# A change to a kernel

A Trainium2 kernel in raw Bass. Each change is traced through the code before it is run; then its result is given, and at the end why.

## The inputs

From the reference program:

~~~python
kernel_name = 'mk_vit_tower_postln_d1_tok_img768_r4_d61e68'
~~~

The reference program's inputs, by name, type and shape:

~~~text
x: float32 [64, 224, 224, 3]
L0_tok_W: float32 [192, 768]
L0_tok_b: float32 [192]
L0_tok_cls_token: float32 [1, 1, 192]
L0_tok_pos_embed: float32 [1, 197, 192]
L0_attn_w_in: float32 [768, 192]
L0_attn_w_conv: float32 [384, 1, 4]
L0_attn_w_xproj: float32 [33, 384]
L0_attn_w_dt: float32 [384, 1]
L0_attn_b_dt: float32 [384]
L0_attn_a_log: float32 [384, 16]
L0_attn_d_param: float32 [384]
L0_attn_w_out: float32 [192, 384]
L0_ffn_W_qkv: float32 [576, 192]
L0_ffn_b_qkv: float32 [576]
L0_ffn_W_gate: float32 [8, 192]
L0_ffn_b_gate: float32 [8]
L0_ffn_A: float32 [8, 16, 192]
L0_ffn_B_lora: float32 [8, 576, 16]
L0_ffn_W_proj: float32 [192, 192]
L0_ffn_b_proj: float32 [192]
~~~

## The kernel

This version passes the check below. Parts that the changes do not touch are left out, as marked.

~~~python
import concourse.bass as bass
from concourse import mybir
from contextlib import ExitStack
NB, SIDE, PATCH, CH = 64, 14, 16, 3
EMB, DIN, NST, NTAP = 192, 384, 16, 4
NEXP, RANK, ALPHA = 8, 16, 32
HEADS, HD = 12, 16
LTOK = SIDE * SIDE + 1
NPATCH = SIDE * SIDE
G = 2
NPAIR = NB // G
T = G * LTOK
TP = G * NPATCH
KP = CH * PATCH * PATCH // 128
DC = DIN // 128
ROWS = (LTOK + 1) // 2
NTILE = 2 * G
HSLOT = 32
HPC = 128 // HSLOT
HC = HEADS // HPC
QPC = 6
QC = HEADS // QPC
MROW = QPC * HD
PADW = 256
SCALE = float(HD) ** -0.5
EPS = 1e-5
LN_EXP_TABLES, SILU_TABLES = 6, 18
class Pair:
    def __init__(self, j, off):
        self.j, self.off = j, off
    def plus(self, d):
        return Pair(self.j, self.off + d)
    @property
    def parity(self):
        return self.off % 2
    def has(self, d):
        return self.j is not None or self.off + d >= 0
    def times(self, k, c):
        v = self.off * k + c
        return v if self.j is None else self.j * (2 * k) + v
class Order:
    def __init__(self, names):
        self.names = list(names)
        self.at = {n: k for k, n in enumerate(self.names)}
        assert len(self.at) == len(self.names)
        self.n = 0
    def step(self, name):
        assert self.names[self.n % len(self.names)] == name, (name, self.names[self.n % len(self.names)])
        self.n += 1
        return 1
    def count(self, pair, name):
        return pair.times(len(self.names), self.at[name] + 1)
def tower_kernel(nc, x, w_patch, pos, cls, b_patch, w_in, w_conv, w_proj_bc, w_proj_dt, w_dt, b_dt,
# ... lines 54 to 56 left out
    ALU = mybir.AluOpType
    ACT = mybir.ActivationFunctionType
    AX = mybir.AxisListType
    ctx = ExitStack()
    with ctx:
        def sb(name, shape, dt=fp32):
            return ctx.enter_context(nc.sbuf_tensor(name, shape, dt))
        def sem(name):
            return ctx.enter_context(nc.semaphore(name))
# ... lines 66 to 77 left out
        wout_sb = sb("wout_sb", [128, DC, EMB])
# ... lines 79 to 82 left out
        wo_sb = sb("wo_sb", [128, HC, EMB])
        res0_sb = sb("res0_sb", [128, EMB])
        res1_sb = sb("res1_sb", [128, EMB])
        resb_sb = sb("resb_sb", [128, EMB])
# ... lines 87 to 93 left out
        hT = [[sb(f"hT{m}_{b}", [128, G, LTOK]) for m in range(2)] for b in range(2)]
# ... lines 95 to 101 left out
        bc = [sb(f"bc{b}", [96, T], bf16) for b in range(2)]
        bcrest = sb("bcrest", [64, T])
        NA, NU = 2, 4
# ... lines 105 to 108 left out
        st = sb("st", [ROWS, NTILE, 6])
        mv = sb("mv", [ROWS, NTILE, 2])
        rs = sb("rs", [ROWS, NTILE])
        h1 = sb("h1", [ROWS, NTILE, PADW])
        h1T = [sb(f"h1T{m}", [128, T]) for m in range(2)]
# ... lines 114 to 116 left out
        aw = sb("aw", [128, T])
        km = sb("km", [128, HEADS, T])
# ... lines 119 to 121 left out
        pT = [sb(f"pT{k}", [ROWS, 2, HPC, LTOK]) for k in range(2)]
        wrank = pT[0][:].rearrange("p k h t -> p (k h t)")[:, 0:NTILE * 128]
        o = sb("o", [128, HC, T])
        rinv = y
        fin = h1[:, :, 0:EMB]
        eps_sb = sb("eps_sb", [ROWS, 1])
        PS = ctx.enter_context(nc.psum_tensor("PS", [128, 8, 512], fp32))
        BB, CB, AB, FB = 0, 2, 4, 7
        NBC, NAB = 2, 3
# ... lines 131 to 136 left out
        s_out = sem("s_out")
# ... lines 138 to 143 left out
        SMALL = 2.0 ** -6
# ... lines 145 to 165 left out
        a_done = Order(steps)
        groups = [(g, j) for g in range(G) for j in range(HC)]
        smax = [(g, qt, hp) for g in range(G) for qt in range(2) for hp in range(HEADS // 2)]
        uses = [("out0", "d", "norm1"), ("out1", "d", "norm3"), ("h1T0", "a", "h1T0"), ("h1T1", "a", "h1T1"),
                ("gate", "d", "gd"), ("down", "a", "down"), ("spread", "d", "aw"),
                ("v0", "a", "v1"), ("v1", "a", "v3")]
        for j in range(QC):
# ... lines 173 to 180 left out
                seq += [("pv", k - 1)]
        for s in seq:
            uses.append(("t%d%d%d" % s[1:], "a", "e%d%d%d" % s[1:]) if s[0] == "t" else (f"pv{s[1]}", "a", f"o{s[1]}"))
        uses += [(f"r{j}", "a", f"lr{j}") for j in range(HC)] + [("proj0", "d", "fin1"), ("proj1", "d", "fin3")]
        turn = {u[0]: k for k, u in enumerate(uses)}
        gated = sem("gated")
        z_done = Order(["yz"])
        attn_pe = sem("attn_pe")
        a_pe = Order([u[0] for u in uses])
        attn_act = sem("attn_act")
        a_act = Order(["ln0", "ln1", "h1T0", "h1T1", "ge", "down"]
                      + [f"v{t}" for t in range(NTILE)]
                      + [n for j in range(QC) for n in [f"k{j}{i}" for i in range(QPC)] + [f"q{j}"]]
                      + [("e%d%d%d" % s[1:]) if s[0] == "t" else f"o{s[1]}" for s in seq]
                      + [f"lr{j}" for j in range(HC)] + ["er", "ln2", "ln3"])
        attn_dve = sem("attn_dve")
        a_dve = Order([f"st{t}" for t in range(NTILE)] + [f"mv{t}" for t in range(NTILE)]
                      + [f"norm{t}" for t in range(NTILE)]
                      + ["gmx", "gd", "gs", "gr", "gp"]
                      + [f"{a}0" for a in ("gm", "ge", "gc", "gt", "go")] + ["gx"]
                      + [f"{a}1" for a in ("gm", "ge", "gc", "gt", "go")] + ["gu", "gw", "gwr", "aw"]
                      + [f"max{k}" for k in range(len(smax))] + [f"qm{j}" for j in range(QC)]
                      + ["on"] + [f"ft{t}" for t in range(NTILE)] + [f"fv{t}" for t in range(NTILE)]
                      + [f"fin{t}" for t in range(NTILE)])
        def apart(engine):
            engine.sem_inc(s_apart, 1)
        def bank(name):
            return AB + turn[name] % NAB
        def last_read(p, name):
            k = turn[name] - NAB
            if k < 0:
                if not p.has(-1):
                    return attn_act, None
                k = max(i for i in range(len(uses)) if i % NAB == turn[name] % NAB)
                p = p.plus(-1)
            _, who, what = uses[k]
            return (attn_act, a_act.count(p, what)) if who == "a" else (attn_dve, a_dve.count(p, what))
        def cols(tile):
            g, qt = tile // 2, tile % 2
            a = g * LTOK + qt * (LTOK - ROWS)
            return slice(a, a + ROWS)
        def flat(t):
            return t[:, :, :].rearrange("p c t -> p (c t)")
        def tok(h):
            return h[:, :, :].rearrange("p g t -> p (g t)")
        score_plan = [f"s{k}" for k in range(len(smax))]
        value_plan = [("t%d%d%d" % s[1:]) if s[0] == "t" else f"pv{s[1]}" for s in seq]
        FRONT = {"patch", "xz", "conv", "silu", "raw", "series", "bc", "log", "chosen"}
        TAIL = {"proj", "fin"}
        pe_plan = {0: ["patch0", "proj"], 1: ["out0", "out1"], 2: ["patch1", "h1T"], 3: ["gate", "xz0", "xz1"],
                   4: ["spread", "v", "k0"], 5: ["q0", "k1", "q1", "xz2"],
                   6: ["xz3"] + score_plan[:6] + ["xz4"], 7: score_plan[6:14] + ["xz5"], 8: score_plan[14:22],
                   9: score_plan[22:] + ["raw", "m"] + value_plan[:2],
                   10: value_plan[2:8], 11: ["bc"] + value_plan[8:14], 12: value_plan[14:20], 13: value_plan[20:26],
                   14: value_plan[26:], 15: ["r"]}
        act_plan = {1: ["fin"], 2: ["norm"], 3: ["h1T", "xz0"], 4: ["gate", "xz1", "v", "k0"],
                    5: ["q0", "k1", "q1", "xz2"], 6: ["xz3", "xz4"], 7: ["xz5"], 8: ["silu"],
                    9: ["raw"] + value_plan[:2], 10: value_plan[2:8], 11: value_plan[8:14], 12: ["log"] + value_plan[14:20],
                    13: value_plan[20:26], 14: value_plan[26:], 15: ["r"]}
        dve_plan = {0: ["yz"], 1.6: ["fin"], 2.6: ["patch0", "norm"], 3: ["patch1"], 4: ["gate", "conv0"], 4.6: ["aw"],
                    5.3: ["conv1"], 6.6: ["conv2"] + score_plan[:6], 7.6: score_plan[6:14], 8.6: score_plan[14:22],
                    9.6: score_plan[22:] + ["m"], 10.6: ["series"], 11.6: ["bc"], 13: ["chosen"], 15.6: ["r"]}
        pool_plan = {11: ["series"], 13: ["chosen"]}
        def works(plan, n, f, a, z):
            for w in plan.get(n, []):
                p = z if w in TAIL else f if w.rstrip("0123456789") in FRONT else a
                if p:
                    yield w, p
        def program(engine, loop, part):
            def it(j, i, f=True, s=True, a=True, z=True):
                part(Pair(j, i + 1) if f else None, Pair(j, i) if s else None,
                     Pair(j, i - 1) if a else None, Pair(j, i - 2) if z else None)
# ... lines 253 to 262 left out
        NLOADS = 31
        block = ctx.enter_context(nc.Block())
        @block.sync
        def _(sp):
# ... lines 267 to 280 left out
            def part(f, s, a, z):
                if f:
                    if f.has(-1):
                        sp.wait_ge(front_pe, f_pe.count(f.plus(-1), "patch1"))
                    src = x[f.off] if f.j is None else x[f.j * 2 + f.off]
                    sp.dma_start(xin[:], src).then_inc(s_x, 16)
                if z:
                    sp.wait_ge(attn_dve, a_dve.count(z, "fin3"))
                    dst = out[z.off] if z.j is None else out[z.j * 2 + z.off]
                    sp.dma_start(dst[:, 0:ROWS, :].rearrange("g t e -> t g e"),
                                 fin[:, 0:NTILE:2, :]).then_inc(s_out, 16)
                    sp.dma_start(dst[:, ROWS:LTOK, :].rearrange("g t e -> t g e"),
                                 fin[1:ROWS, 1:NTILE:2, :]).then_inc(s_out, 16)
            program(sp, None, part)
            sp.wait_ge(s_out, 32 * NPAIR)
        @block.gpsimd
        def _(pool):
            pool.wait_ge(s_setup2, 2)
            def add_state(p, n):
                if n == 0:
                    pool.wait_ge(skip_term, k_done.count(p, DC - 1))
                else:
                    pool.wait_ge(state_summed, n_done.count(p, n - 1))
                pool.wait_ge(c_applied, hc_done.count(p, n))
                nc.gpsimd.tensor_tensor(flat(yacc), flat(yacc), flat(state[n % NU]),
                                        ALU.add).then_inc(state_summed, n_done.step(n))
# ... lines 307 to 325 left out
            def part(f, s, a, z):
                for n in steps:
                    if s and n >= 1:
                        add_state(s, n - 1)
                    for w, p in works(pool_plan, n, f, a, z):
                        front(p, w)
                if s:
                    add_state(s, NST - 1)
            program(pool, None, part)
        @block.scalar
        def _(act):
            act.wait_ge(s_load, 16 * NLOADS)
            def tables(number):
                nc.scalar.add_instruction(mybir.InstLoadActFuncSet(
                    name=nc.get_next_instruction_name(), engine=mybir.EngineType.Activation,
                    act_func_set_id=number, ins=[], outs=[]))
# ... lines 342 to 357 left out
            def skip(p):
                if p.has(-1):
                    act.wait_ge(gated, z_done.count(p.plus(-1), "yz"))
                for c in range(DC):
                    nc.scalar.activation(yacc[:, c, :], xs[p.parity][:, c, :], ACT.Copy,
                                         scale=d_sb[:, c:c + 1]).then_inc(skip_term, k_done.step(c))
            def front(f, what):
# ... lines 365 to 387 left out
                if what == "raw":
# ... lines 389 to 395 left out
                    for c in range(DC):
                        nc.scalar.activation(cv[:, c, :], fbank, ACT.Relu, scale=wdt_sb[:, c:c + 1],
                                                        bias=bdt_sb[:, c:c + 1]).then_inc(front_act, f_act.step(f"relu{c}"))
                    act.wait_ge(front_act, f_act.count(f, f"abs{DC - 1}"))
                    nc.scalar.activation(flat(ex), flat(ex), ACT.Exp, scale=-1.0).then_inc(front_act, f_act.step("ep"))
                if what == "log":
                    act.wait_ge(front_pool, f_pool.count(f, "small"))
                    nc.scalar.activation(flat(dtx[f.parity]), flat(ex), ACT.Ln, bias=1.0).then_inc(front_act, f_act.step("lp"))
            def attn(a, what):
                if what in ("norm", "fin"):
                    act.wait_ge(attn_dve, a_dve.count(a, f"mv{NTILE - 1}" if what == "norm" else f"fv{NTILE - 1}"))
                    n0, n1 = ("ln0", "ln1") if what == "norm" else ("ln2", "ln3")
                    nc.scalar.activation(rs[:], mv[:, :, 1], ACT.Ln, bias=eps_sb[:]).then_inc(attn_act, a_act.step(n0))
                    act.wait_ge(attn_act, a_act.count(a, n0))
                    nc.scalar.activation(rs[:], rs[:], ACT.Exp, scale=-0.5).then_inc(attn_act, a_act.step(n1))
                if what == "h1T":
                    for m in range(2):
                        act.wait_ge(attn_pe, a_pe.count(a, f"h1T{m}"))
                        if m == 0:
                            if a.has(-1):
                                act.wait_ge(attn_pe, a_pe.count(a.plus(-1), "proj1"))
                        nc.scalar.activation(h1T[m][:], PS[:, bank(f"h1T{m}"), 0:T], ACT.Copy).then_inc(attn_act, a_act.step(f"h1T{m}"))
                if what == "gate":
                    act.wait_ge(attn_dve, a_dve.count(a, "gd"))
                    nc.scalar.activation(gk[0][:], gk[0][:], ACT.Exp).then_inc(attn_act, a_act.step("ge"))
                    act.wait_ge(attn_pe, a_pe.count(a, "down"))
                    nc.scalar.activation(ad[:], PS[:, bank("down"), 0:T], ACT.Copy).then_inc(attn_act, a_act.step("down"))
                if what == "v":
                    for t in range(NTILE):
# ... lines 425 to 435 left out
                if what[0] == "q" and len(what) == 2:
                    j = int(what[1])
                    act.wait_ge(attn_pe, a_pe.count(a, what))
                    nc.scalar.activation(q[:, j, :], PS[:, bank(what), 0:T], ACT.Copy).then_inc(attn_act, a_act.step(what))
                if what[0] == "t":
                    k, kt, hp = (int(c) for c in what[1:])
                    act.wait_ge(attn_pe, a_pe.count(a, what))
                    if k >= 2:
                        act.wait_ge(attn_pe, a_pe.count(a, f"pv{k - 2}"))
                    else:
                        if a.has(-1):
                            act.wait_ge(attn_pe, a_pe.count(a.plus(-1), f"pv{len(groups) + k - 2}"))
                    nc.scalar.activation(
                        pT[k % 2][:, kt, 2 * hp:2 * hp + 2, :].rearrange("p h t -> p (h t)"),
                        PS[0:ROWS, bank(what), 0:T], ACT.Exp, scale=SCALE).then_inc(attn_act, a_act.step("e" + what[1:]))
                if what[:2] == "pv":
                    k = int(what[2])
                    g, j = groups[k]
                    act.wait_ge(attn_pe, a_pe.count(a, what))
                    if k == 0:
                        if a.has(-1):
                            act.wait_ge(attn_pe, a_pe.count(a.plus(-1), "proj1"))
                    nc.scalar.activation(o[:, j, g * LTOK:(g + 1) * LTOK], PS[:, bank(what), 0:LTOK],
                                                    ACT.Copy).then_inc(attn_act, a_act.step(f"o{k}"))
                if what == "r":
                    for j in range(HC):
                        act.wait_ge(attn_pe, a_pe.count(a, f"r{j}"))
                        nc.scalar.activation(rinv[:, j, :], PS[:, bank(f"r{j}"), 0:T], ACT.Ln).then_inc(attn_act, a_act.step(f"lr{j}"))
                    act.wait_ge(attn_act, a_act.count(a, f"lr{HC - 1}"))
                    nc.scalar.activation(flat(rinv), flat(rinv), ACT.Exp, scale=-1.0).then_inc(attn_act, a_act.step("er"))
            act.wait_ge(s_setup2, 2)
            def part(f, s, a, z):
                if s:
                    decay(s, 0)
                for n in steps:
                    if s and n + 1 < NST:
                        decay(s, n + 1)
                    if s and n == 1:
                        skip(s)
                    for w, p in works(act_plan, n, f, a, z):
                        (front if p is f else attn)(p, w)
            program(act, None, part)
        @block.vector
        def _(dve):
            TT, TS, STT = nc.vector.tensor_tensor, nc.vector.tensor_scalar, nc.vector.scalar_tensor_tensor
# ... lines 481 to 506 left out
            def term(p, n):
                if n == 0:
                    dve.wait_ge(front_pool, f_pool.count(p, "dtx"))
                dve.wait_ge(b_broadcast, b_done.count(p, n))
                if n >= NU:
                    dve.wait_ge(state_summed, n_done.count(p, n - NU))
                else:
                    if p.has(-1):
                        dve.wait_ge(state_summed, n_done.count(p.plus(-1), NST + n - NU))
                bb = PS[:, BB + n % NBC:BB + n % NBC + 1, 0:T].to_broadcast([128, DC, T])
                TT(state[n % NU][:], dtx[p.parity][:], bb, ALU.mult).then_inc(input_term, u_done.step(n))
            def times_c(p, n):
                dve.wait_ge(c_broadcast, c_done.count(p, n))
                dve.wait_ge(scanned, h_done.count(p, n))
                cb = PS[:, CB + n % NBC:CB + n % NBC + 1, 0:T].to_broadcast([128, DC, T])
                TT(state[n % NU][:], state[n % NU][:], cb, ALU.mult).then_inc(c_applied, hc_done.step(n))
            def scan(p, n):
                dve.wait_ge(decayed, a_done.count(p, n))
                dve.wait_ge(input_term, u_done.count(p, n))
                nc.vector.tensor_tensor_scan(
                    flat(state[n % NU]), abar[n % NA][:].rearrange("p c g t -> p (c g t)"), flat(state[n % NU]),
                    0.0, ALU.mult, ALU.add).then_inc(scanned, h_done.step(n))
            def front(f, what):
# ... lines 530 to 568 left out
                if what == "chosen":
                    dve.wait_ge(front_act, f_act.count(f, "lp"))
                    TS(flat(ex), flat(ex), -SMALL, 0.0, ALU.add, ALU.max).then_inc(front_dve, f_dve.step("large"))
                    dve.wait_ge(front_dve, f_dve.count(f, "large"))
                    apart(dve)
                    nc.vector.copy_predicated(flat(dt[b]), flat(ex).bitcast(mybir.dt.uint32), flat(dtx[b])).then_inc(front_dve, f_dve.step("chosen"))
            def attn(a, what):
                b = a.parity
                V = nc.vector
                def norm(names, source, dest):
                    s, m, w, ready, act_name = names
                    for t in range(NTILE):
                        if t % 2 == 0:
                            dve.wait_ge(attn_pe, a_pe.count(a, f"{ready}{t // 2}"))
                        V.bn_stats(st[:, t, :], source(t)).then_inc(attn_dve, a_dve.step(f"{s}{t}"))
                    dve.wait_ge(attn_dve, a_dve.count(a, f"{s}{NTILE - 1}"))
                    apart(dve)
                    for t in range(NTILE):
                        V.bn_aggr(mv[:, t, :], st[:, t, :]).then_inc(attn_dve, a_dve.step(f"{m}{t}"))
                    dve.wait_ge(attn_act, a_act.count(a, act_name))
                    for t in range(NTILE):
                        dve.wait_ge(attn_dve, a_dve.count(a, f"{m}{t}"))
                        TS(dest(t), source(t), mv[:, t, 0:1], rs[:, t:t + 1], ALU.subtract, ALU.mult).then_inc(attn_dve, a_dve.step(f"{w}{t}"))
                if what == "yz":
                    dve.wait_ge(state_summed, n_done.count(a, NST - 1))
                    if a.has(-1):
                        dve.wait_ge(attn_dve, a_dve.count(a.plus(-1), "on"))
                    TT(flat(y), flat(yacc), flat(sz[b]), ALU.mult).then_inc(gated, z_done.step("yz"))
                if what == "norm":
                    if a.j is not None or a.off > 0:
                        dve.wait_ge(s_out, a.times(32, 0))
                    norm(("st", "mv", "norm", "out", "ln1"),
                         lambda t: PS[0:ROWS, bank(f"out{t // 2}"), (t % 2) * EMB:(t % 2 + 1) * EMB],
                         lambda t: h1[:, t, 0:EMB])
                if what == "gate":
                    lg = PS[0:ROWS, bank("gate"), 0:NTILE * NEXP].rearrange("p (t n) -> p t n", n=NEXP)
                    def wide(v):
                        return v[:].rearrange("p (t o) -> p t o", o=1).to_broadcast([ROWS, NTILE, NEXP])
# ... lines 607 to 642 left out
                if what[0] == "s" and what[1:].isdigit():
# ... lines 644 to 647 left out
                    V.reduce_max(
                        mpad[:, 2 * g + qt, 128 * j + MROW + i:128 * j + MROW + i + 2],
                        PS[0:ROWS, bank(what), 0:T].rearrange("p (h t) -> p h t", h=2), AX.X).then_inc(attn_dve, a_dve.step(f"max{k}"))
                if what == "m":
                    for j in range(QC):
                        dve.wait_ge(attn_pe, a_pe.count(a, f"m{j}"))
                        dve.wait_ge(attn_act, a_act.count(a, f"q{j}"))
                        TT(q[:, j, :], q[:, j, :], PS[:, bank(f"m{j}"), 0:T], ALU.add).then_inc(attn_dve, a_dve.step(f"qm{j}"))
                if what == "r":
                    dve.wait_ge(attn_act, a_act.count(a, "er"))
                    TT(flat(o), flat(o), flat(rinv), ALU.mult).then_inc(attn_dve, a_dve.step("on"))
                if what == "fin":
                    norm(("ft", "fv", "fin", "proj", "ln3"),
                         lambda t: PS[0:ROWS, bank(f"proj{t // 2}"), (t % 2) * EMB:(t % 2 + 1) * EMB],
                         lambda t: fin[:, t, :])
            def part(f, s, a, z):
                if s:
                    term(s, 0)
                for n in steps:
                    if s and n + 1 < NST:
                        term(s, n + 1)
                    for w, p in works(dve_plan, n, f, a, z):
                        (front if p is f else attn)(p, w)
                    if s and n >= 1:
                        times_c(s, n - 1)
                    for w, p in works(dve_plan, n + 0.3, f, a, z):
                        (front if p is f else attn)(p, w)
                    if s:
                        scan(s, n)
                    for w, p in works(dve_plan, n + 0.6, f, a, z):
                        (front if p is f else attn)(p, w)
                if s:
                    times_c(s, NST - 1)
            program(dve, None, part)
        @block.tensor
        def _(pe):
            MM = nc.tensor.matmul
            pe.wait_ge(s_setup2, 2)
            pe.wait_ge(s_setup, 2)
            def b_row(p, n):
                if n == 0:
                    pe.wait_ge(front_dve, f_dve.count(p, "split4"))
                if n >= NBC:
                    pe.wait_ge(input_term, u_done.count(p, n - NBC))
                elif p.has(-1):
                    pe.wait_ge(input_term, u_done.count(p.plus(-1), NST + n - NBC))
                MM(PS[:, BB + n % NBC, 0:T], sel_sb[:, n, :], bc[p.parity][:],
                   start=True, stop=True).then_inc(b_broadcast, b_done.step(n))
            def c_row(p, n):
                if n >= NBC:
                    pe.wait_ge(c_applied, hc_done.count(p, n - NBC))
                elif p.has(-1):
                    pe.wait_ge(c_applied, hc_done.count(p.plus(-1), NST + n - NBC))
                MM(PS[:, CB + n % NBC, 0:T], sel_sb[:, NST + n, :], bc[p.parity][:],
                   start=True, stop=True).then_inc(c_broadcast, c_done.step(n))
            def front(f, what):
# ... lines 704 to 726 left out
                if what in ("raw", "bc"):
                    pe.wait_ge(front_act, f_act.count(f, "xs" if what == "raw" else f"relu{DC - 1}"))
                    rows = 128 if what == "raw" else 96
                    for c in range(DC):
                        w = wraw_sb[:, c, :].to_broadcast([128, 128]) if what == "raw" else wbc_sb[:, c, :]
                        last = MM(PS[0:rows, FB, 0:T], w, xs[b][:, c, :], start=(c == 0), stop=(c == DC - 1))
                    last.then_inc(front_pe, f_pe.step(what))
            def attn(a, what):
                b = a.parity
                if what[:3] == "out" or what == "proj":
                    for k in ((int(what[3]),) if what != "proj" else (0, 1)):
                        name = f"{what[:3]}{k}" if what != "proj" else f"proj{k}"
                        reader, count = last_read(a, name)
                        if count is not None:
                            pe.wait_ge(reader, count)
                        if what == "proj":
                            pe.wait_ge(attn_dve, a_dve.count(a, "on"))
                            pairs = [(lambda c, j=j: o[:, j, c], wo_sb[:, j, :]) for j in range(HC)]
                            pairs += [(lambda c: h1T[0][:, c], res0_sb[:]), (lambda c: h1T[1][0:65, c], resb_sb[0:65, :])]
                        else:
                            pe.wait_ge(gated, z_done.count(a, "yz"))
                            pairs = [(lambda c, j=j: y[:, j, c], wout_sb[:, j, :]) for j in range(DC)]
                            pairs += [(lambda c: tok(hT[b][0])[:, c], res0_sb[:]),
                                      (lambda c: tok(hT[b][1])[0:65, c], res1_sb[0:65, :])]
                        for t in (2 * k, 2 * k + 1):
                            for i, (lhs, rhs) in enumerate(pairs):
                                last = MM(PS[0:ROWS, bank(name), (t % 2) * EMB:(t % 2 + 1) * EMB], lhs(cols(t)), rhs,
                                          start=(i == 0), stop=(i == len(pairs) - 1))
                        last.then_inc(attn_pe, a_pe.step(name))
                if what == "h1T":
                    for m in range(2):
                        reader, count = last_read(a, f"h1T{m}")
                        if count is not None:
                            pe.wait_ge(reader, count)
                        for t in range(NTILE):
                            pe.wait_ge(attn_dve, a_dve.count(a, f"norm{t}"))
                            last = nc.tensor.transpose(PS[:, bank(f"h1T{m}"), cols(t)], h1[:, t, 128 * m:128 * m + 128],
                                                       id_sb[0:ROWS, 0:ROWS])
# ... lines 765 to 866 left out
            def part(f, s, a, z):
                if s:
                    b_row(s, 0)
                    b_row(s, 1)
                for n in steps:
                    if s:
                        if n + 2 < NST:
                            b_row(s, n + 2)
                        c_row(s, n)
                    for w, p in works(pe_plan, n, f, a, z):
                        (front if p is f else attn)(p, w)
            program(pe, None, part)
_NAMES = ["x", "w_patch", "pos", "cls", "b_patch", "w_in", "w_conv", "w_proj_bc", "w_proj_dt", "w_dt", "b_dt",
# ... lines 880 to 883 left out
    def chunks(w, bias=None):
        k, n = w.shape
        kc = -(-k // 128)
        a = np.zeros((kc * 128, n), np.float32)
        a[:k] = w
        if bias is not None:
            a[k] = bias
        return np.ascontiguousarray(a.reshape(kc, 128, n).transpose(1, 0, 2))
# ... lines 892 to 911 left out
    def slots(w):
        a = np.zeros((w.shape[0], 2 * QC, 128), np.float32)
        a[:, :, :MROW] = w[:, :2 * EMB].reshape(w.shape[0], 2 * QC, MROW)
        return a
# ... lines 916 to 938 left out
    km = np.zeros((128, QPC), np.float32)
# ... lines 940 to 947 left out
def kernel(**inputs):
# ... lines 949 to 955 left out
    for name, a in laid.items():
        arrays[f"in_{name}_dram"] = a
        args.append(nc.dram_tensor(f"in_{name}_dram", a.shape, _mybir.dt.from_np(a.dtype), kind="ExternalInput").ap())
    args.append(nc.dram_tensor("out_0_dram", (NPAIR, G, LTOK, EMB), _mybir.dt.float32, kind="ExternalOutput").ap())
# ... lines 960 to 963 left out
~~~

## The check

Each version is built for the chip and then run in the instruction-level simulator with its race detector on. The run must end, and the outputs must be finite and agree with the reference within bounds. A version can fail by a data race, a semaphore race, a deadlock, NaN or inf, wrong values, a read of memory that it has not written, or a refusal by the build. The simulator fills memory that was never written with NaN and refuses most reads of bytes that still belong to an earlier tile.

## Change 1, to the kernel above

~~~diff
--- before.py
+++ after.py
@@ -35,6 +35,9 @@
         return self.off % 2
     def has(self, d):
         return self.j is not None or self.off + d >= 0
+    @property
+    def exists(self):
+        return self.j is not None or 0 <= self.off < NPAIR
     def times(self, k, c):
         v = self.off * k + c
         return v if self.j is None else self.j * (2 * k) + v
@@ -122,8 +125,8 @@
         pT = [sb(f"pT{k}", [ROWS, 2, HPC, LTOK]) for k in range(2)]
         wrank = pT[0][:].rearrange("p k h t -> p (k h t)")[:, 0:NTILE * 128]
         o = sb("o", [128, HC, T])
-        rinv = y
-        fin = h1[:, :, 0:EMB]
+        rinv = km[:, 0:HC, :]
+        fin = pT[1][:].rearrange("p k h t -> p (k h t)")[:, 0:NTILE * EMB].rearrange("p (t e) -> p t e", e=EMB)
         eps_sb = sb("eps_sb", [ROWS, 1])
         PS = ctx.enter_context(nc.psum_tensor("PS", [128, 8, 512], fp32))
         BB, CB, AB, FB = 0, 2, 4, 7
@@ -166,7 +169,8 @@
         a_done = Order(steps)
         groups = [(g, j) for g in range(G) for j in range(HC)]
         smax = [(g, qt, hp) for g in range(G) for qt in range(2) for hp in range(HEADS // 2)]
-        uses = [("out0", "d", "norm1"), ("out1", "d", "norm3"), ("h1T0", "a", "h1T0"), ("h1T1", "a", "h1T1"),
+        uses = [("out0", "d", "norm1"), ("out1", "d", "norm3"), ("proj0", "z", "fin1"), ("proj1", "z", "fin3"),
+                ("h1T0", "a", "h1T0"), ("h1T1", "a", "h1T1"),
                 ("gate", "d", "gd"), ("down", "a", "down"), ("spread", "d", "aw"),
                 ("v0", "a", "v1"), ("v1", "a", "v3")]
         for j in range(QC):
@@ -181,40 +185,49 @@
                 seq += [("pv", k - 1)]
         for s in seq:
             uses.append(("t%d%d%d" % s[1:], "a", "e%d%d%d" % s[1:]) if s[0] == "t" else (f"pv{s[1]}", "a", f"o{s[1]}"))
-        uses += [(f"r{j}", "a", f"lr{j}") for j in range(HC)] + [("proj0", "d", "fin1"), ("proj1", "d", "fin3")]
+        uses += [(f"r{j}", "a", f"lr{j}") for j in range(HC)]
         turn = {u[0]: k for k, u in enumerate(uses)}
         gated = sem("gated")
         z_done = Order(["yz"])
         attn_pe = sem("attn_pe")
-        a_pe = Order([u[0] for u in uses])
+        a_pe = Order([u[0] for u in uses if u[1] != "z"])
+        end_pe = sem("end_pe")
+        z_pe = Order(["proj0", "proj1"])
+        end_act = sem("end_act")
+        z_act = Order(["ln2", "ln3"])
+        end_dve = sem("end_dve")
+        z_dve = Order(["on"] + [f"ft{t}" for t in range(NTILE)] + [f"fv{t}" for t in range(NTILE)]
+                      + [f"fin{t}" for t in range(NTILE)])
         attn_act = sem("attn_act")
         a_act = Order(["ln0", "ln1", "h1T0", "h1T1", "ge", "down"]
                       + [f"v{t}" for t in range(NTILE)]
                       + [n for j in range(QC) for n in [f"k{j}{i}" for i in range(QPC)] + [f"q{j}"]]
                       + [("e%d%d%d" % s[1:]) if s[0] == "t" else f"o{s[1]}" for s in seq]
-                      + [f"lr{j}" for j in range(HC)] + ["er", "ln2", "ln3"])
+                      + [f"lr{j}" for j in range(HC)] + ["er"])
         attn_dve = sem("attn_dve")
         a_dve = Order([f"st{t}" for t in range(NTILE)] + [f"mv{t}" for t in range(NTILE)]
                       + [f"norm{t}" for t in range(NTILE)]
                       + ["gmx", "gd", "gs", "gr", "gp"]
                       + [f"{a}0" for a in ("gm", "ge", "gc", "gt", "go")] + ["gx"]
                       + [f"{a}1" for a in ("gm", "ge", "gc", "gt", "go")] + ["gu", "gw", "gwr", "aw"]
-                      + [f"max{k}" for k in range(len(smax))] + [f"qm{j}" for j in range(QC)]
-                      + ["on"] + [f"ft{t}" for t in range(NTILE)] + [f"fv{t}" for t in range(NTILE)]
-                      + [f"fin{t}" for t in range(NTILE)])
+                      + [f"max{k}" for k in range(len(smax))] + [f"qm{j}" for j in range(QC)])
         def apart(engine):
             engine.sem_inc(s_apart, 1)
         def bank(name):
             return AB + turn[name] % NAB
         def last_read(p, name):
-            k = turn[name] - NAB
-            if k < 0:
-                if not p.has(-1):
-                    return attn_act, None
-                k = max(i for i in range(len(uses)) if i % NAB == turn[name] % NAB)
-                p = p.plus(-1)
-            _, who, what = uses[k]
-            return (attn_act, a_act.count(p, what)) if who == "a" else (attn_dve, a_dve.count(p, what))
+            for d in (0, -1, -2):
+                for i in reversed(range(turn[name] if d == 0 else len(uses))):
+                    _, who, what = uses[i]
+                    owner = p.plus(d - 1 if who == "z" else d)
+                    if i % NAB != turn[name] % NAB or not owner.exists:
+                        continue
+                    if who == "z":
+                        return end_dve, z_dve.count(owner, what)
+                    if who == "a":
+                        return attn_act, a_act.count(owner, what)
+                    return attn_dve, a_dve.count(owner, what)
+            return attn_dve, None
         def cols(tile):
             g, qt = tile // 2, tile % 2
             a = g * LTOK + qt * (LTOK - ROWS)
@@ -226,20 +239,21 @@
         score_plan = [f"s{k}" for k in range(len(smax))]
         value_plan = [("t%d%d%d" % s[1:]) if s[0] == "t" else f"pv{s[1]}" for s in seq]
         FRONT = {"patch", "xz", "conv", "silu", "raw", "series", "bc", "log", "chosen"}
-        TAIL = {"proj", "fin"}
-        pe_plan = {0: ["patch0", "proj"], 1: ["out0", "out1"], 2: ["patch1", "h1T"], 3: ["gate", "xz0", "xz1"],
-                   4: ["spread", "v", "k0"], 5: ["q0", "k1", "q1", "xz2"],
+        TAIL = {"on", "proj", "fin"}
+        pe_plan = {0: ["patch0", "out0", "out1"], 1: ["proj"], 2: ["h1T", "gate"], 3: ["patch1", "spread"],
+                   4: ["v", "k0", "q0", "xz0"], 5: ["k1", "q1", "xz1", "xz2"],
                    6: ["xz3"] + score_plan[:6] + ["xz4"], 7: score_plan[6:14] + ["xz5"], 8: score_plan[14:22],
                    9: score_plan[22:] + ["raw", "m"] + value_plan[:2],
                    10: value_plan[2:8], 11: ["bc"] + value_plan[8:14], 12: value_plan[14:20], 13: value_plan[20:26],
                    14: value_plan[26:], 15: ["r"]}
-        act_plan = {1: ["fin"], 2: ["norm"], 3: ["h1T", "xz0"], 4: ["gate", "xz1", "v", "k0"],
-                    5: ["q0", "k1", "q1", "xz2"], 6: ["xz3", "xz4"], 7: ["xz5"], 8: ["silu"],
+        act_plan = {1: ["norm"], 2: ["h1T"], 3: ["gate", "fin"], 4: ["v", "k0", "q0", "xz0"],
+                    5: ["k1", "q1", "xz1", "xz2"], 6: ["xz3", "xz4"], 7: ["xz5"], 8: ["silu"],
                     9: ["raw"] + value_plan[:2], 10: value_plan[2:8], 11: value_plan[8:14], 12: ["log"] + value_plan[14:20],
                     13: value_plan[20:26], 14: value_plan[26:], 15: ["r"]}
-        dve_plan = {0: ["yz"], 1.6: ["fin"], 2.6: ["patch0", "norm"], 3: ["patch1"], 4: ["gate", "conv0"], 4.6: ["aw"],
-                    5.3: ["conv1"], 6.6: ["conv2"] + score_plan[:6], 7.6: score_plan[6:14], 8.6: score_plan[14:22],
-                    9.6: score_plan[22:] + ["m"], 10.6: ["series"], 11.6: ["bc"], 13: ["chosen"], 15.6: ["r"]}
+        dve_plan = {0: ["yz"], 0.6: ["on"], 1.6: ["norm", "patch0"], 3: ["gate"], 3.6: ["fin", "patch1", "aw"],
+                    4.6: ["conv0"],
+                    5.6: ["conv1"], 6.6: ["conv2"] + score_plan[:6], 7.6: score_plan[6:14], 8.6: score_plan[14:22],
+                    9.6: score_plan[22:] + ["m"], 10.6: ["series"], 11.6: ["bc"], 13: ["chosen"]}
         pool_plan = {11: ["series"], 13: ["chosen"]}
         def works(plan, n, f, a, z):
             for w in plan.get(n, []):
@@ -285,7 +299,7 @@
                     src = x[f.off] if f.j is None else x[f.j * 2 + f.off]
                     sp.dma_start(xin[:], src).then_inc(s_x, 16)
                 if z:
-                    sp.wait_ge(attn_dve, a_dve.count(z, "fin3"))
+                    sp.wait_ge(end_dve, z_dve.count(z, "fin3"))
                     dst = out[z.off] if z.j is None else out[z.j * 2 + z.off]
                     sp.dma_start(dst[:, 0:ROWS, :].rearrange("g t e -> t g e"),
                                  fin[:, 0:NTILE:2, :]).then_inc(s_out, 16)
@@ -402,18 +416,22 @@
                     act.wait_ge(front_pool, f_pool.count(f, "small"))
                     nc.scalar.activation(flat(dtx[f.parity]), flat(ex), ACT.Ln, bias=1.0).then_inc(front_act, f_act.step("lp"))
             def attn(a, what):
-                if what in ("norm", "fin"):
-                    act.wait_ge(attn_dve, a_dve.count(a, f"mv{NTILE - 1}" if what == "norm" else f"fv{NTILE - 1}"))
-                    n0, n1 = ("ln0", "ln1") if what == "norm" else ("ln2", "ln3")
-                    nc.scalar.activation(rs[:], mv[:, :, 1], ACT.Ln, bias=eps_sb[:]).then_inc(attn_act, a_act.step(n0))
-                    act.wait_ge(attn_act, a_act.count(a, n0))
-                    nc.scalar.activation(rs[:], rs[:], ACT.Exp, scale=-0.5).then_inc(attn_act, a_act.step(n1))
+                if what == "norm":
+                    act.wait_ge(attn_dve, a_dve.count(a, f"mv{NTILE - 1}"))
+                    nc.scalar.activation(rs[:], mv[:, :, 1], ACT.Ln, bias=eps_sb[:]).then_inc(attn_act, a_act.step("ln0"))
+                    act.wait_ge(attn_act, a_act.count(a, "ln0"))
+                    nc.scalar.activation(rs[:], rs[:], ACT.Exp, scale=-0.5).then_inc(attn_act, a_act.step("ln1"))
+                if what == "fin":
+                    act.wait_ge(end_dve, z_dve.count(a, f"fv{NTILE - 1}"))
+                    nc.scalar.activation(rs[:], mv[:, :, 1], ACT.Ln, bias=eps_sb[:]).then_inc(end_act, z_act.step("ln2"))
+                    act.wait_ge(end_act, z_act.count(a, "ln2"))
+                    nc.scalar.activation(rs[:], rs[:], ACT.Exp, scale=-0.5).then_inc(end_act, z_act.step("ln3"))
                 if what == "h1T":
                     for m in range(2):
                         act.wait_ge(attn_pe, a_pe.count(a, f"h1T{m}"))
                         if m == 0:
                             if a.has(-1):
-                                act.wait_ge(attn_pe, a_pe.count(a.plus(-1), "proj1"))
+                                act.wait_ge(end_pe, z_pe.count(a.plus(-1), "proj1"))
                         nc.scalar.activation(h1T[m][:], PS[:, bank(f"h1T{m}"), 0:T], ACT.Copy).then_inc(attn_act, a_act.step(f"h1T{m}"))
                 if what == "gate":
                     act.wait_ge(attn_dve, a_dve.count(a, "gd"))
@@ -440,6 +458,8 @@
                 if what[0] == "t":
                     k, kt, hp = (int(c) for c in what[1:])
                     act.wait_ge(attn_pe, a_pe.count(a, what))
+                    if what == "t100" and a.has(-1):
+                        act.wait_ge(s_out, a.times(32, 0))
                     if k >= 2:
                         act.wait_ge(attn_pe, a_pe.count(a, f"pv{k - 2}"))
                     else:
@@ -454,7 +474,7 @@
                     act.wait_ge(attn_pe, a_pe.count(a, what))
                     if k == 0:
                         if a.has(-1):
-                            act.wait_ge(attn_pe, a_pe.count(a.plus(-1), "proj1"))
+                            act.wait_ge(end_pe, z_pe.count(a.plus(-1), "proj1"))
                     nc.scalar.activation(o[:, j, g * LTOK:(g + 1) * LTOK], PS[:, bank(what), 0:LTOK],
                                                     ACT.Copy).then_inc(attn_act, a_act.step(f"o{k}"))
                 if what == "r":
@@ -575,29 +595,33 @@
             def attn(a, what):
                 b = a.parity
                 V = nc.vector
-                def norm(names, source, dest):
-                    s, m, w, ready, act_name = names
+                def norm(names, done, order, pe_done, first, second, act_done, deviation, source, dest):
+                    s, m, w = names
                     for t in range(NTILE):
-                        if t % 2 == 0:
-                            dve.wait_ge(attn_pe, a_pe.count(a, f"{ready}{t // 2}"))
-                        V.bn_stats(st[:, t, :], source(t)).then_inc(attn_dve, a_dve.step(f"{s}{t}"))
-                    dve.wait_ge(attn_dve, a_dve.count(a, f"{s}{NTILE - 1}"))
+                        if t == 0:
+                            dve.wait_ge(pe_done, first)
+                        if t == 2:
+                            dve.wait_ge(pe_done, second)
+                        V.bn_stats(st[:, t, :], source(t)).then_inc(done, order.step(f"{s}{t}"))
+                    dve.wait_ge(done, order.count(a, f"{s}{NTILE - 1}"))
                     apart(dve)
                     for t in range(NTILE):
-                        V.bn_aggr(mv[:, t, :], st[:, t, :]).then_inc(attn_dve, a_dve.step(f"{m}{t}"))
-                    dve.wait_ge(attn_act, a_act.count(a, act_name))
+                        V.bn_aggr(mv[:, t, :], st[:, t, :]).then_inc(done, order.step(f"{m}{t}"))
+                    dve.wait_ge(act_done, deviation)
                     for t in range(NTILE):
-                        dve.wait_ge(attn_dve, a_dve.count(a, f"{m}{t}"))
-                        TS(dest(t), source(t), mv[:, t, 0:1], rs[:, t:t + 1], ALU.subtract, ALU.mult).then_inc(attn_dve, a_dve.step(f"{w}{t}"))
+                        dve.wait_ge(done, order.count(a, f"{m}{t}"))
+                        TS(dest(t), source(t), mv[:, t, 0:1], rs[:, t:t + 1], ALU.subtract,
+                           ALU.mult).then_inc(done, order.step(f"{w}{t}"))
                 if what == "yz":
                     dve.wait_ge(state_summed, n_done.count(a, NST - 1))
                     if a.has(-1):
-                        dve.wait_ge(attn_dve, a_dve.count(a.plus(-1), "on"))
+                        dve.wait_ge(attn_pe, a_pe.count(a.plus(-1), "out1"))
                     TT(flat(y), flat(yacc), flat(sz[b]), ALU.mult).then_inc(gated, z_done.step("yz"))
                 if what == "norm":
-                    if a.j is not None or a.off > 0:
-                        dve.wait_ge(s_out, a.times(32, 0))
-                    norm(("st", "mv", "norm", "out", "ln1"),
+                    if a.has(-1):
+                        dve.wait_ge(attn_pe, a_pe.count(a.plus(-1), "h1T1"))
+                    norm(("st", "mv", "norm"), attn_dve, a_dve, attn_pe, a_pe.count(a, "out0"), a_pe.count(a, "out1"),
+                         attn_act, a_act.count(a, "ln1"),
                          lambda t: PS[0:ROWS, bank(f"out{t // 2}"), (t % 2) * EMB:(t % 2 + 1) * EMB],
                          lambda t: h1[:, t, 0:EMB])
                 if what == "gate":
@@ -653,11 +677,12 @@
                         dve.wait_ge(attn_pe, a_pe.count(a, f"m{j}"))
                         dve.wait_ge(attn_act, a_act.count(a, f"q{j}"))
                         TT(q[:, j, :], q[:, j, :], PS[:, bank(f"m{j}"), 0:T], ALU.add).then_inc(attn_dve, a_dve.step(f"qm{j}"))
-                if what == "r":
+                if what == "on":
                     dve.wait_ge(attn_act, a_act.count(a, "er"))
-                    TT(flat(o), flat(o), flat(rinv), ALU.mult).then_inc(attn_dve, a_dve.step("on"))
+                    TT(flat(o), flat(o), flat(rinv), ALU.mult).then_inc(end_dve, z_dve.step("on"))
                 if what == "fin":
-                    norm(("ft", "fv", "fin", "proj", "ln3"),
+                    norm(("ft", "fv", "fin"), end_dve, z_dve, end_pe, z_pe.count(a, "proj0"), z_pe.count(a, "proj1"),
+                         end_act, z_act.count(a, "ln3"),
                          lambda t: PS[0:ROWS, bank(f"proj{t // 2}"), (t % 2) * EMB:(t % 2 + 1) * EMB],
                          lambda t: fin[:, t, :])
             def part(f, s, a, z):
@@ -733,26 +758,31 @@
                     last.then_inc(front_pe, f_pe.step(what))
             def attn(a, what):
                 b = a.parity
-                if what[:3] == "out" or what == "proj":
-                    for k in ((int(what[3]),) if what != "proj" else (0, 1)):
-                        name = f"{what[:3]}{k}" if what != "proj" else f"proj{k}"
-                        reader, count = last_read(a, name)
+                if what[:3] == "out":
+                    reader, count = last_read(a, what)
+                    if count is not None:
+                        pe.wait_ge(reader, count)
+                    pe.wait_ge(gated, z_done.count(a, "yz"))
+                    for t in (2 * int(what[3]), 2 * int(what[3]) + 1):
+                        dst = PS[0:ROWS, bank(what), (t % 2) * EMB:(t % 2 + 1) * EMB]
+                        for j in range(DC):
+                            MM(dst, y[:, j, cols(t)], wout_sb[:, j, :], start=(j == 0), stop=False)
+                        MM(dst, tok(hT[b][0])[:, cols(t)], res0_sb[:], start=False, stop=False)
+                        last = MM(dst, tok(hT[b][1])[0:65, cols(t)], res1_sb[0:65, :], start=False, stop=True)
+                    last.then_inc(attn_pe, a_pe.step(what))
+                if what == "proj":
+                    for k in range(2):
+                        reader, count = last_read(a.plus(1), f"proj{k}")
                         if count is not None:
                             pe.wait_ge(reader, count)
-                        if what == "proj":
-                            pe.wait_ge(attn_dve, a_dve.count(a, "on"))
-                            pairs = [(lambda c, j=j: o[:, j, c], wo_sb[:, j, :]) for j in range(HC)]
-                            pairs += [(lambda c: h1T[0][:, c], res0_sb[:]), (lambda c: h1T[1][0:65, c], resb_sb[0:65, :])]
-                        else:
-                            pe.wait_ge(gated, z_done.count(a, "yz"))
-                            pairs = [(lambda c, j=j: y[:, j, c], wout_sb[:, j, :]) for j in range(DC)]
-                            pairs += [(lambda c: tok(hT[b][0])[:, c], res0_sb[:]),
-                                      (lambda c: tok(hT[b][1])[0:65, c], res1_sb[0:65, :])]
+                        pe.wait_ge(end_dve, z_dve.count(a, "on"))
                         for t in (2 * k, 2 * k + 1):
-                            for i, (lhs, rhs) in enumerate(pairs):
-                                last = MM(PS[0:ROWS, bank(name), (t % 2) * EMB:(t % 2 + 1) * EMB], lhs(cols(t)), rhs,
-                                          start=(i == 0), stop=(i == len(pairs) - 1))
-                        last.then_inc(attn_pe, a_pe.step(name))
+                            dst = PS[0:ROWS, bank(f"proj{k}"), (t % 2) * EMB:(t % 2 + 1) * EMB]
+                            for j in range(HC):
+                                MM(dst, o[:, j, cols(t)], wo_sb[:, j, :], start=(j == 0), stop=False)
+                            MM(dst, h1T[0][:, cols(t)], res0_sb[:], start=False, stop=False)
+                            last = MM(dst, h1T[1][0:65, cols(t)], resb_sb[0:65, :], start=False, stop=True)
+                        last.then_inc(end_pe, z_pe.step(f"proj{k}"))
                 if what == "h1T":
                     for m in range(2):
                         reader, count = last_read(a, f"h1T{m}")
~~~

### Trace

**Step 1: the hunks in order.**
- `Pair.exists` is a new bounds test used by `last_read`.
- `rinv` moves from `y` to `km[:, 0:HC, :]`. `fin` moves from `h1` to the first 768 columns of `pT[1]`.
- `uses`: `proj0` and `proj1` move from the end to turns 2 and 3, owner "z". This shifts banks 4 to 6 for every later name.
- New semaphores `end_pe`, `end_act`, `end_dve` with orders `z_pe`, `z_act`, `z_dve`. The tail names leave `a_pe`, `a_act`, `a_dve`.
- `last_read` becomes a search over d = 0, -1, -2.
- `TAIL` gains "on". The plans of PE, ACT and DVE are re-timed.
- SP: the store waits `end_dve`.
- ACT: `fin` is split from `norm`. h1T and pv0 wait `end_pe`. `t100` waits `s_out`.
- DVE: `norm` takes its semaphores as arguments. yz waits `out1` of the pair before. norm waits `h1T1` of the pair before. "on" runs as a tail part.
- PE: `out` and `proj` are separated, and proj asks `last_read(a.plus(1), ...)`.

**Step 2: new home of rinv.** HC = 12/4 = 3, so `rinv` covers heads 0 to 2 of `km` (12 heads, T = 394, default fp32). It is written at `lr{j}` after `attn_pe` reaches `r{j}`. PE matmuls complete in program order (the Trainium skill, "TensorE: Matmul & The Clock Gate"), so that pair's earlier reads of `km` are finished. The next writer is ACT's `k` part at step 4, while DVE `on` reads `rinv` at 0.6. ACT first passes `act.wait_ge(end_pe, z_pe.count(a.plus(-1), "proj1"))`, and proj waited on `end_dve` "on". That chain closes the reuse.

**Step 3: new home of fin.** ROWS = 99, and `pT[1]` flattens to 2·4·197 = 1576 columns. Columns 0 to 767 lie in kt = 0, whose extent is 788. Old readers are the odd-k pv matmuls of pair z, which precede proj(z) on PE, and fin waits for `end_pe`. The new overwriter is exp of pair a. `act.wait_ge(s_out, a.times(32, 0))` asks for 32·a, and for a = 1 that is both stores of pair 0. Whether t100 is the first k = 1 entry depends on lines left out. Fin(z) against the older store is ordered through t100(z), which waited for 32·z. Nothing open on the printed lines.

**Step 4: y and h1.** yz overwrites `y` once `out1` of the pair before is complete, and `rinv` no longer lives there. norm overwrites `h1` after `h1T1` of the pair before, whose transposes are the printed readers. Both hold.

**Step 5: st, mv, rs shared by norm(a) and fin(z).** On DVE norm is at 1.6 and fin at 3.6. On ACT norm is at 1 and fin at 3. fin's bn_aggr would overwrite `mv` after norm's TS ops, and ACT's Ln read of `mv` precedes `ln1`, which norm awaited. Reuse is ordered in that direction.

**Step 6: banks.** AB = 4, NAB = 3. Turns: out0 = 0 (bank 4), out1 = 1 (bank 5), proj0 = 2 (bank 6), proj1 = 3 (bank 4), h1T0 = 4 (bank 5), h1T1 = 5 (bank 6), gate = 6 (bank 4). PE issues out at 0, proj at 1, h1T then gate at 2, which agrees with the turns.

**Step 7: last_read at the edges.** For p = 0, out0: no earlier turn matches, pairs -1 and -2 do not exist, so it returns None. For the final proj, p is pair 32. At d = 0 the match `out0` is rejected by `exists`, and d = -1 gives the last bank use of pair 31. For p = 0, h1T1: i = 2 is proj0 with owner -1, which is skipped, so there is no wait. The ends are sound.

**Step 8: last_read for a = 1, z = 0.** For h1T0 (turn 4) the match is i = 1, out1, so PE waits for `norm3` of pair 1. DVE issues that at 1.6, so it can be met. For h1T1 (turn 5), i runs 4, 3, 2, and i = 2 satisfies 2 % 3 = 5 % 3. The entry is `("proj0", "z", "fin1")` and its owner is pair 0, which exists. PE therefore waits for `end_dve` at `z_dve.count(0, "fin1")` before the m = 1 transposes. z_dve lists on, four ft, four fv, fin0, fin1, so that value is 11. Can DVE reach 11 without those transposes?

**Step 9: who releases fin1(0).** In DVE's `norm` for fin, before any TS, stands `dve.wait_ge(act_done, deviation)`, here `end_act` ≥ `z_act.count(0, "ln3")` = 2. ln3 is issued by ACT in part "fin". `act_plan` has `2: ["h1T"], 3: ["gate", "fin"]`, so in the same iteration ACT first runs h1T for pair 1. That part contains `act.wait_ge(attn_pe, a_pe.count(a, f"h1T{m}"))` for m = 1, and nothing after it issues on ACT until PE has done h1T1 of pair 1.

The circle is:
- PE: h1T1(1) waits for fin1(0) from DVE.
- DVE: fin1(0) waits for ln3(0) from ACT.
- ACT: ln3(0) stands behind the wait for h1T1(1) from PE.

Each wait is in a printed line, and each engine issues its own stream in order.

**Step 10: can another increment open the circle?** `end_dve` is incremented only by z_dve steps. The value 11 needs fin1(0) itself, since on, ft and fv make 9 and fin0 makes 10. `end_act` gets only ln2 and ln3. `attn_pe` needs h1T1(1). No other pair is ahead, because z = 0 is the first. `proj` runs at PE step 1, before h1T, so it does not help: its results are ready but cannot be normalised. A second circle probably exists through DVE part "gate" at 3 before "fin" at 3.6, with PE's gate in proj1's bank 4. The wait lines there are left out, and the first circle does not need them.

**Step 11: remaining places.** The first iteration with a = 0 has no z and runs through. Matmul start/stop flags in out and proj cover the same chains as before, as sequential groups in disjoint columns. SP's store of pair 0 waits for fin3, which never comes.

**Step 12: weighing.** Steps 2 to 7 turn up no race or bad operand on the printed lines. The circle of steps 8 to 10 arises in the first iteration that holds both pair 1 in attention and pair 0 in the tail, on every schedule. The forecast is that PE, DVE and ACT stop waiting on one another, before any output is stored.

Verdict before the run: it deadlocks (chance of passing: 3 in 100).

### Result

The version deadlocked.

~~~text
DeadlockException: Deadlock detected!
simulate(): machine quiescent with 30 timeline(s) still parked — deadlock:
  core 0 I-1004: parked on SemWait { wait: SyncWait { sync_type: semaphore, id: 120, ant_name: Some("attn_pe"), wait_mode: sem_ge_imm, wait_value: Some(76), wait_reg: None }, receive_overhead_ns: 8 }
  core 0 I-297: parked on SemWait { wait: SyncWait { sync_type: semaphore, id: 117, ant_name: Some("c_applied"), wait_mode: sem_ge_imm, wait_value: Some(35), wait_reg: None }, receive_overhead_ns: 35 }
[cut]
~~~

## Trying a fix

Steps 8 to 10: `attn_pe` 76 is 72+4, ACT's `h1T1` wait for pair 1 (72 names, likely). `c_applied` 35 is 32+3, Pool's `add_state`, behind DVE's "gate"; the rest is cut. "fin" must precede "h1T" on ACT and "gate" on DVE; the patch also awaits `norm3`.

~~~diff
--- before.py
+++ after.py
@@ -247,9 +247,9 @@
                    10: value_plan[2:8], 11: ["bc"] + value_plan[8:14], 12: value_plan[14:20], 13: value_plan[20:26],
                    14: value_plan[26:], 15: ["r"]}
-        act_plan = {1: ["norm"], 2: ["h1T"], 3: ["gate", "fin"], 4: ["v", "k0", "q0", "xz0"],
+        act_plan = {1: ["norm"], 2: ["fin", "h1T"], 3: ["gate"], 4: ["v", "k0", "q0", "xz0"],
                     5: ["k1", "q1", "xz1", "xz2"], 6: ["xz3", "xz4"], 7: ["xz5"], 8: ["silu"],
                     9: ["raw"] + value_plan[:2], 10: value_plan[2:8], 11: value_plan[8:14], 12: ["log"] + value_plan[14:20],
                     13: value_plan[20:26], 14: value_plan[26:], 15: ["r"]}
-        dve_plan = {0: ["yz"], 0.6: ["on"], 1.6: ["norm", "patch0"], 3: ["gate"], 3.6: ["fin", "patch1", "aw"],
+        dve_plan = {0: ["yz"], 0.6: ["on"], 1.6: ["norm", "patch0"], 2.6: ["fin"], 3: ["gate"], 3.6: ["patch1", "aw"],
                     4.6: ["conv0"],
                     5.6: ["conv1"], 6.6: ["conv2"] + score_plan[:6], 7.6: score_plan[6:14], 8.6: score_plan[14:22],
@@ -682,4 +682,6 @@
                     TT(flat(o), flat(o), flat(rinv), ALU.mult).then_inc(end_dve, z_dve.step("on"))
                 if what == "fin":
+                    if a.plus(1).exists:
+                        dve.wait_ge(attn_dve, a_dve.count(a.plus(1), f"norm{NTILE - 1}"))
                     norm(("ft", "fv", "fin"), end_dve, z_dve, end_pe, z_pe.count(a, "proj0"), z_pe.count(a, "proj1"),
                          end_act, z_act.count(a, "ln3"),
~~~

ACT now issues `ln3` before it waits for `h1T1`, and DVE issues `fin3` before it waits for the gate, so banks 6 and 4 are freed by work that needs only proj. The `norm3` wait orders fin after norm now that the gate no longer separates them; the last pair skips it. The main risk is a second fault in the re-timed front parts, whose waits are left out. Chance of passing: 77 in 100.

The patched version passed the check.

The pass confirms that moving "fin" ahead cures the ring; the patched version was not run on a chip. It gives up fin behind the gate; the `norm3` wait, not tested alone, may be more order than needed.

That "fin" must precede DVE's "gate", and that DVE parked there, rest on the gate's left-out waits. Of the printed waits for 35 only Pool's can be reached, since PE is held in step 2, before `c_row` 4. "Work that needs only proj" is false: fin now also waits for `norm3`.

## Why change 1 failed

The rule comes from the code: a wait must not stand, in one engine's stream, ahead of work that its producer needs. Before the change, "fin" stood ahead of "norm" and "h1T" on ACT and ahead of "norm" and "gate" on DVE, so the bank's release was already issued. A chip would hang too, since the Trainium skill's "Debugging Trainium Hangs" names unsatisfiable semaphore waits as a cause (not run).

The trace in hindsight. The trace's forecast was right. Steps 8 and 9 decided it, and their counts hold.

Step 7 is false for one of the two projections: "At d = 0 the match `out0` is rejected by `exists`". That is true of `proj1` (turn 3); `proj0` (turn 2) has no match at d = 0. Both still end at pair 31.

The second circle of step 10 rested on left-out gate waits. The value 35 supports it and suggests that DVE parked there; the patched version orders fin before gate and lacks it. Step 2's `k` writer and step 3's `t100` position also rested on left-out lines.

To carry over. When a buffer gets a new previous reader, check on every engine that this reader, and all it needs, is issued before any wait for the buffer's new user or for work that stands behind that user.
